# Graph attention layer, then two-step diffusion with nucleus-truncated attention and layer norm

A Trainium2 kernel in Tile, and a series of changes to it. Each change is traced through the code, then its result is given.

The first part normalizes `x`, projects it per head, and runs masked multi-head attention over 22 row tiles (21 of 128 rows, one of 20), storing `x1_d` and accumulating row and column sums of `adj`. The second part runs two steps. For each row tile, `nucleus` forms logits on the Tensor engine and bisects a threshold on the Vector engine; matmuls then produce an adjacency product, the attention product and a projection through `u_sb`. Step 0 leaves `xf_d`, `xa_d`, `y_d` and `kq_1` for step 1, which also applies the final layer norm and writes `out`. Tiles come from pools with fixed slots per tag, and the framework derives the semaphore waits that the data needs from tracked reads and writes.

## The inputs

The reference program's inputs, by name, type and shape:

~~~text
x: float32 [2708, 512]
adj: float32 [2708, 2708]
L0_gnn_W: float32 [8, 512, 64]
L0_gnn_b: float32 [8, 64]
L0_gnn_a_self: float32 [8, 64]
L0_gnn_a_neigh: float32 [8, 64]
L1_gnn_W1: float32 [512, 64]
L1_gnn_W2: float32 [64, 64]
L1_gnn_W3: float32 [512, 64]
L1_gnn_U1: float32 [2, 512, 512]
L1_gnn_U2: float32 [2, 512, 512]
L1_gnn_U3: float32 [2, 512, 512]
L1_gnn_gamma: float32 [512]
L1_gnn_beta: float32 [512]
~~~

## The kernel

This version passes the check below.

~~~python
from contextlib import ExitStack
import concourse.bass as bass
import concourse.tile as tile
from concourse import mybir
from concourse.masks import make_identity
from concourse._compat import with_exitstack
F32 = mybir.dt.float32
BF16 = mybir.dt.bfloat16
AF = mybir.ActivationFunctionType
OP = mybir.AluOpType
AX = mybir.AxisListType
PSUM = bass.MemoryType.PSUM
DRAM = bass.MemoryType.DRAM
P = 128
NEG_INF = -10000000000.0
LEAKY_ALPHA = 0.2
LN_EPS = 1e-5
P_NUC = 0.9
SEARCH_LOG2 = 4
SEARCH_STEPS = 24
@with_exitstack
def kernel_body(
    ctx: ExitStack,
    tc: tile.TileContext,
    x: bass.AP,
    adj: bass.AP,
    adj_t: bass.AP,
    w_gat: bass.AP,
    b_gat: bass.AP,
    a_self: bass.AP,
    a_neigh: bass.AP,
    w1: bass.AP,
    w2: bass.AP,
    w3: bass.AP,
    u1: bass.AP,
    u2: bass.AP,
    u3: bass.AP,
    gamma: bass.AP,
    beta: bass.AP,
    out: bass.AP,
):
    nc = tc.nc
    N, D = x.shape
    H, _, DH = w_gat.shape
    DA = w1.shape[1]
    STEPS = u1.shape[0]
    assert D == H * DH == 512 and STEPS == 2 and DA == 64
    KD = D // P
    NT = -(-N // P)
    rows = [min(P, N - i * P) for i in range(NT)]
    cols = [slice(i * P, i * P + rows[i]) for i in range(NT)]
    NFULL = N // P
    NCH = -(-N // 512)
    CW = -(-(-(-N // NCH)) // 4) * 4
    chunks = [(c, min(c + CW, N)) for c in range(0, N, CW)]
    TG = 4
    tgroups = [list(range(g, min(g + TG, NT))) for g in range(0, NT, TG)]
    SG = 6
    sgroups = [list(range(g, min(g + SG, NT))) for g in range(0, NT, SG)]
    dram = ctx.enter_context(tc.tile_pool(name="dram", bufs=1, space=DRAM))
    const = ctx.enter_context(tc.tile_pool(name="const", bufs=1))
    x1_d = dram.tile([N, D], F32, name="x1_d")
    y_d = dram.tile([N, D], F32, name="y_d")
    xf_d = dram.tile([N, D], F32, name="xf_d")
    xa_d = dram.tile([N, D], F32, name="xa_d")
    en_d = dram.tile([H, N], F32, name="en_d")
    ident = const.tile([P, P], F32, name="ident")
    make_identity(nc, ident)
    ones = const.tile([P, 1], F32, name="ones")
    nc.vector.memset(ones, 1.0)
    nhalf = const.tile([P, 1], F32, name="nhalf")
    nc.vector.memset(nhalf, -0.5)
    rsum = const.tile([P, NT], F32, name="rsum")
    csum = const.tile([P, NT], F32, name="csum")
    rinv = const.tile([P, NT], F32, name="rinv")
    cinv = const.tile([P, NT], F32, name="cinv")
    ratio = const.tile([P, NT], F32, name="ratio")
    kq_1 = const.tile([P, N], F32, name="kq_1")
    def row_bcast(ap, n):
        return bass.AP(tensor=ap.tensor, offset=ap.offset, ap=[[0, P], [1, n]])
    def layernorm(pool, src, dst, pr):
        st = pool.tile([P, 6], F32, name="ln_st")
        mv = pool.tile([P, 2], F32, name="ln_mv")
        rs = pool.tile([P, 1], F32, name="ln_rs")
        nc.vector.bn_stats(st[:pr], src)
        nc.vector.bn_aggr(mv[:pr], st[:pr])
        nc.gpsimd.tensor_scalar(rs[:pr], mv[:pr, 1:2], LN_EPS, None, op0=OP.add)
        nc.gpsimd.tensor_tensor(rs[:pr], rs[:pr], nhalf[:pr], OP.pow)
        nc.vector.tensor_scalar(dst, src, mv[:pr, 0:1], rs[:pr], op0=OP.subtract, op1=OP.mult)
    def transposed(pool, psum, src, pr, name):
        pt = psum.tile([P, KD, P], F32, name="tp")
        for k in range(KD):
            nc.tensor.transpose(pt[:, k, :pr], src[:pr, k * P:(k + 1) * P], ident[:pr, :pr])
        dst = pool.tile([P, KD, P], F32, name=name)
        nc.scalar.copy(dst[:, :, :pr], pt[:, :, :pr])
        return dst
    def transposed_group(pool, psum, src, grp, pr, engine):
        pt = psum.tile([P, TG, P], F32, name="tp")
        for i, c in enumerate(grp):
            nc.tensor.transpose(pt[:rows[c], i, :pr], src[:pr, cols[c]], ident[:pr, :pr])
        at = pool.tile([P, TG, P], F32, name="at")
        full = sum(rows[c] == P for c in grp)
        parts = [(P, 0, full)] if full else []
        if full < len(grp):
            parts.append((rows[grp[-1]], full, len(grp)))
        for r, i0, i1 in parts:
            engine(at[:r, i0:i1, :pr], pt[:r, i0:i1, :pr])
        return at
    with ExitStack() as l0:
        big = l0.enter_context(tc.tile_pool(name="l0", bufs=1))
        feats = big.tile([P, NT, D], F32, name="feats")
        es = big.tile([P, NT, H], F32, name="es")
        en_b = big.tile([P, H, N], F32, name="en_b")
        b_b = big.tile([P, D], F32, name="b_b")
        nc.sync.dma_start(out=b_b, in_=row_bcast(b_gat, D))
        with tc.tile_pool(name="l0w", bufs=1) as wp, tc.tile_pool(name="l0p", bufs=2) as pp, \
                tc.tile_pool(name="l0ps", bufs=2, space=PSUM) as ps:
            w_sb = wp.tile([P, KD, D], F32, name="w_sb")
            for k in range(KD):
                nc.sync.dma_start(
                    out=w_sb[:, k, :].rearrange("p (h d) -> p h d", h=H),
                    in_=w_gat[:, k * P:(k + 1) * P, :].rearrange("h p d -> p h d"),
                )
            as_b = wp.tile([P, D], F32, name="as_b")
            an_b = wp.tile([P, D], F32, name="an_b")
            nc.sync.dma_start(out=as_b, in_=row_bcast(a_self, D))
            nc.sync.dma_start(out=an_b, in_=row_bcast(a_neigh, D))
            en_t = wp.tile([H, N], F32, name="en_t")
            for t in range(NT):
                pr = rows[t]
                xt = pp.tile([P, D], F32, name="xt", bufs=3)
                nc.sync.dma_start(out=xt[:pr], in_=x[cols[t], :])
                h = pp.tile([P, D], F32, name="h")
                layernorm(pp, xt[:pr], h[:pr], pr)
                nc.gpsimd.tensor_scalar(h[:pr], h[:pr], 0.0, None, op0=OP.max)
                h_t = transposed(pp, ps, h, pr, "h_t")
                pf = ps.tile([P, D], F32, name="pf")
                for k in range(KD):
                    nc.tensor.matmul(pf[:pr], lhsT=h_t[:, k, :pr], rhs=w_sb[:, k, :],
                                     start=(k == 0), stop=(k == KD - 1))
                nc.scalar.copy(feats[:pr, t, :], pf[:pr])
                en = pp.tile([P, H], F32, name="en")
                for vec, dst in ((as_b, es[:pr, t, :]), (an_b, en[:pr])):
                    prod = pp.tile([P, D], F32, name="prod")
                    nc.vector.tensor_mul(prod[:pr], feats[:pr, t, :], vec[:pr])
                    nc.vector.tensor_reduce(dst, prod[:pr].rearrange("p (h d) -> p h d", h=H),
                                            axis=AX.X, op=OP.add)
                pe = ps.tile([P, P], F32, name="pe")
                nc.tensor.transpose(pe[:H, :pr], en[:pr], ident[:pr, :pr])
                nc.scalar.copy(en_t[:, cols[t]], pe[:H, :pr])
            nc.sync.dma_start(out=en_d, in_=en_t)
            for hd in range(H):
                nc.sync.dma_start(out=en_b[:, hd, :], in_=row_bcast(en_d[hd:hd + 1, :], N))
        adjp = l0.enter_context(tc.tile_pool(name="l0adj", bufs=2))
        work = l0.enter_context(tc.tile_pool(name="l0work", bufs=2))
        small = l0.enter_context(tc.tile_pool(name="l0small", bufs=3))
        ps_t = l0.enter_context(tc.tile_pool(name="l0pst", bufs=4, space=PSUM))
        ps_o = l0.enter_context(tc.tile_pool(name="l0pso", bufs=2, space=PSUM))
        ps_c = l0.enter_context(tc.tile_pool(name="l0psc", bufs=1, space=PSUM))
        pcs = ps_c.tile([P, NT], F32, name="pcs")
        for t in range(NT):
            pr = rows[t]
            mask = adjp.tile([P, N], F32, name="mask")
            nc.sync.dma_start(out=mask[:pr], in_=adj[cols[t], :])
            xt = work.tile([P, D], F32, name="xt0")
            nc.sync.dma_start(out=xt[:pr], in_=x[cols[t], :])
            nc.scalar.activation(mask[:pr], mask[:pr], AF.Copy, accum_out=rsum[:pr, t:t + 1])
            for j in range(NT):
                nc.tensor.matmul(pcs[:rows[j], j:j + 1], lhsT=mask[:pr, cols[j]], rhs=ones[:pr],
                                 start=(t == 0 and j == 0), stop=(t == NT - 1 and j == NT - 1),
                                 skip_group_check=True)
            nc.vector.tensor_scalar(mask[:pr], mask[:pr], 1.0, -NEG_INF, op0=OP.subtract, op1=OP.mult)
            den = small.tile([P, H], F32, name="den")
            po = ps_o.tile([P, D], F32, name="po")
            for hd in range(H):
                e = work.tile([P, N], F32, name="e")
                nc.scalar.activation(e[:pr], en_b[:pr, hd, :], AF.Identity, bias=es[:pr, t, hd:hd + 1])
                nc.vector.scalar_tensor_tensor(e[:pr], e[:pr], LEAKY_ALPHA, e[:pr],
                                               op0=OP.mult, op1=OP.max)
                mx = small.tile([P, 1], F32, name="mx")
                nc.vector.tensor_tensor_reduce(e[:pr], e[:pr], mask[:pr], 1.0, -3.0e38,
                                               OP.add, OP.max, accum_out=mx[:pr])
                nmx = small.tile([P, 1], F32, name="nmx")
                nc.gpsimd.tensor_scalar(nmx[:pr], mx[:pr], -1.0, None, op0=OP.mult)
                nc.scalar.activation(e[:pr], e[:pr], AF.Exp, bias=nmx[:pr],
                                     accum_out=den[:pr, hd:hd + 1])
                for g, grp in enumerate(tgroups):
                    at = transposed_group(small, ps_t, e, grp, pr,
                                          nc.vector.tensor_copy if g % 3 == 2 else nc.scalar.copy)
                    for i, c in enumerate(grp):
                        nc.tensor.matmul(po[:pr, hd * DH:(hd + 1) * DH], lhsT=at[:rows[c], i, :pr],
                                         rhs=feats[:rows[c], c, hd * DH:(hd + 1) * DH],
                                         start=(c == 0), stop=(c == NT - 1))
            rden = small.tile([P, H], F32, name="rden")
            nc.vector.reciprocal(rden[:pr], den[:pr])
            o = work.tile([P, D], F32, name="o")
            nc.vector.tensor_mul(o[:pr].rearrange("p (h d) -> p h d", h=H),
                                 po[:pr].rearrange("p (h d) -> p h d", h=H),
                                 rden[:pr].unsqueeze(2).to_broadcast([pr, H, DH]))
            nc.gpsimd.tensor_add(o[:pr], o[:pr], b_b[:pr])
            nc.vector.scalar_tensor_tensor(o[:pr], o[:pr], 0.0, xt[:pr], op0=OP.max, op1=OP.add)
            nc.gpsimd.dma_start(out=x1_d[cols[t], :], in_=o[:pr])
        if NFULL:
            nc.vector.tensor_copy(csum[:, :NFULL], pcs[:, :NFULL])
        if NFULL < NT:
            nc.vector.tensor_copy(csum[:rows[-1], NFULL:], pcs[:rows[-1], NFULL:])
    for r, c0, c1 in [(P, 0, NFULL), (rows[-1], NFULL, NT)]:
        if c0 == c1:
            continue
        s = (slice(0, r), slice(c0, c1))
        for v, inv in ((rsum, rinv), (csum, cinv)):
            nc.vector.tensor_scalar(v[s], v[s], 1.0, 1e-12, op0=OP.add, op1=OP.max)
            nc.vector.reciprocal(inv[s], v[s])
        nc.vector.tensor_mul(ratio[s], cinv[s], rsum[s])
    w1_sb = const.tile([P, KD, DA], F32, name="w1_sb")
    w3_sb = const.tile([P, KD, DA], F32, name="w3_sb")
    w2_sb = const.tile([DA, DA], F32, name="w2_sb")
    nc.sync.dma_start(out=w1_sb, in_=w1.rearrange("(k p) a -> p k a", p=P))
    nc.sync.dma_start(out=w3_sb, in_=w3.rearrange("(k p) a -> p k a", p=P))
    nc.sync.dma_start(out=w2_sb, in_=w2)
    def project(pool, psum, v_t, t, dst):
        pr = rows[t]
        pk = psum.tile([P, P], F32, name="tp")
        for k in range(KD):
            nc.tensor.matmul(pk[:DA, :pr], lhsT=w3_sb[:, k, :], rhs=v_t[:, k, :pr],
                             start=(k == 0), stop=(k == KD - 1))
        nc.scalar.copy(dst[:DA, cols[t]], pk[:DA, :pr])
        pq = psum.tile([P, P], F32, name="tp")
        for k in range(KD):
            nc.tensor.matmul(pq[:DA, :pr], lhsT=w1_sb[:, k, :], rhs=v_t[:, k, :pr],
                             start=(k == 0), stop=(k == KD - 1))
        q = pool.tile([DA, P], F32, name="q_t")
        nc.scalar.copy(q[:, :pr], pq[:DA, :pr])
        pq2 = psum.tile([P, P], F32, name="tp")
        nc.tensor.matmul(pq2[:DA, :pr], lhsT=w2_sb, rhs=q[:, :pr], start=True, stop=True)
        nc.scalar.copy(dst[DA:2 * DA, cols[t]], pq2[:DA, :pr])
    def nucleus(pools, t, kq_s):
        wide, small, ps_l = pools
        pr = rows[t]
        q = small.tile([DA, P], F32, name="q2")
        nc.scalar.copy(q[:, :pr], kq_s[DA:2 * DA, cols[t]])
        y = wide.tile([P, N], F32, name="y", bufs=wide_bufs["y"])
        for c0, c1 in chunks:
            pl = ps_l.tile([P, CW], F32, name="pl")
            nc.tensor.matmul(pl[:pr, :c1 - c0], lhsT=q[:, :pr], rhs=kq_s[:DA, c0:c1],
                             start=True, stop=True)
            nc.scalar.copy(y[:pr, c0:c1], pl[:pr, :c1 - c0])
        nmx = small.tile([P, 1], F32, name="nmx1")
        nc.vector.tensor_reduce(nmx[:pr], y[:pr], axis=AX.X, op=OP.max, negate=True)
        nc.scalar.activation(y[:pr], y[:pr], AF.Identity, bias=nmx[:pr])
        p = wide.tile([P, N + 1], F32, name="p", bufs=wide_bufs["p"])
        total = small.tile([P, 1], F32, name="total")
        nc.scalar.activation(p[:pr, :N], y[:pr], AF.Exp, accum_out=total[:pr])
        thr = small.tile([P, 1], F32, name="thr")
        nc.vector.tensor_scalar(thr[:pr], total[:pr], P_NUC, None, op0=OP.mult)
        mid = small.tile([P, 1], F32, name="mid")
        nc.vector.memset(mid[:pr], -(2.0 ** (SEARCH_LOG2 - 1)))
        mass = small.tile([P, 1], F32, name="mass")
        d = small.tile([P, 1], F32, name="d")
        for i in range(SEARCH_STEPS):
            junk = wide.tile([P, N], BF16, name="junk")
            nc.vector.scalar_tensor_tensor(junk[:pr], y[:pr], mid[:pr], p[:pr, :N],
                                           op0=OP.is_gt, op1=OP.mult, accum_out=mass[:pr])
            full = 2.0 ** (SEARCH_LOG2 - 1 - i)
            down = full if i == SEARCH_STEPS - 1 else full / 2
            nc.vector.tensor_scalar(d[:pr], mass[:pr], thr[:pr], full, op0=OP.is_ge, op1=OP.mult)
            nc.vector.scalar_tensor_tensor(mid[:pr], mid[:pr], down, d[:pr],
                                           op0=OP.subtract, op1=OP.add)
        hi = small.tile([P, 1], F32, name="hi")
        nc.vector.tensor_scalar(hi[:pr], mid[:pr], 2.0 ** (SEARCH_LOG2 - SEARCH_STEPS), None, op0=OP.add)
        keep = wide.tile([P, N], F32, name="keep", bufs=wide_bufs["keep"])
        above = small.tile([P, 1], F32, name="above")
        nc.vector.scalar_tensor_tensor(keep[:pr], y[:pr], hi[:pr], p[:pr, :N],
                                       op0=OP.is_gt, op1=OP.mult, accum_out=above[:pr])
        nc.vector.scalar_tensor_tensor(y[:pr], y[:pr], mid[:pr], p[:pr, :N], op0=OP.is_gt, op1=OP.mult)
        nc.gpsimd.tensor_sub(y[:pr], y[:pr], keep[:pr])
        nc.vector.tensor_copy(p[:pr, 0:1], above[:pr])
        nc.vector.tensor_tensor_scan(p[:pr, 1:N + 1], y[:pr], y[:pr], above[:pr], OP.add, OP.bypass)
        nc.vector.scalar_tensor_tensor(y[:pr], p[:pr, :N], thr[:pr], y[:pr], op0=OP.is_lt, op1=OP.mult)
        den = small.tile([P, 1], F32, name="den1")
        nc.vector.scalar_tensor_tensor(keep[:pr], keep[:pr], 1.0, y[:pr],
                                       op0=OP.mult, op1=OP.add, accum_out=den[:pr])
        rden = small.tile([P, 1], F32, name="rden1")
        nc.vector.reciprocal(rden[:pr], den[:pr])
        return keep, rden
    def load_adj(pool, grp, t):
        a = pool.tile([P, SG, P], F32, name="adj_c")
        full = sum(rows[c] == P for c in grp)
        if full:
            nc.sync.dma_start(
                out=a[:, :full, :rows[t]],
                in_=adj_t[grp[0] * P:(grp[0] + full) * P, cols[t]].rearrange("(c p) n -> p c n", p=P),
            )
        if full < len(grp):
            c = grp[-1]
            nc.sync.dma_start(out=a[:rows[c], full, :rows[t]], in_=adj_t[cols[c], cols[t]])
        return a
    for s in range(STEPS):
        last = s == STEPS - 1
        with ExitStack() as st:
            big = st.enter_context(tc.tile_pool(name=f"s{s}big", bufs=1))
            wide = st.enter_context(tc.tile_pool(name=f"s{s}wide", bufs=1))
            adjp = st.enter_context(tc.tile_pool(name=f"s{s}adj", bufs=2))
            work = st.enter_context(tc.tile_pool(name=f"s{s}work", bufs=1))
            trp = st.enter_context(tc.tile_pool(name=f"s{s}tr", bufs=2))
            small = st.enter_context(tc.tile_pool(name=f"s{s}small", bufs=2))
            ps_t = st.enter_context(tc.tile_pool(name=f"s{s}pst", bufs=2, space=PSUM))
            ps_l = st.enter_context(tc.tile_pool(name=f"s{s}psl", bufs=2, space=PSUM))
            ps_a = st.enter_context(tc.tile_pool(name=f"s{s}psa", bufs=1, space=PSUM))
            wide_bufs = {"y": 1, "p": 1, "keep": 1} if last else {"y": 2, "p": 2, "keep": 1}
            u_sb = big.tile([P, 3, KD, D], F32, name="u_sb")
            for i, u in enumerate((u1, u2, u3)):
                nc.sync.dma_start(out=u_sb[:, i], in_=u[s].rearrange("(k p) e -> p k e", p=P))
            va = big.tile([P, NT, D], F32, name="va")
            if not last:
                vf, kq_s = va, big.tile([P, N], F32, name="kq_0")
                for t in range(NT):
                    pr = rows[t]
                    x1 = work.tile([P, D], F32, name="x1", bufs=3)
                    nc.sync.dma_start(out=x1[:pr], in_=x1_d[cols[t], :])
                    layernorm(small, x1[:pr], va[:pr, t, :], pr)
                    nc.gpsimd.tensor_scalar(va[:pr, t, :], va[:pr, t, :], 0.0, None, op0=OP.max)
                    v_t = transposed(trp, ps_t, va[:, t, :], pr, "v_t")
                    project(small, ps_t, v_t, t, kq_s)
            else:
                kq_s = kq_1
                vf = big.tile([P, NT, D], F32, name="vf")
                for t in range(NT):
                    nc.sync.dma_start(out=vf[:rows[t], t, :], in_=xf_d[cols[t], :])
                    nc.sync.dma_start(out=va[:rows[t], t, :], in_=xa_d[cols[t], :])
                g_b = big.tile([P, D], F32, name="g_b")
                be_b = big.tile([P, D], F32, name="be_b")
                nc.sync.dma_start(out=g_b, in_=row_bcast(gamma, D))
                nc.sync.dma_start(out=be_b, in_=row_bcast(beta, D))
            for t in range(NT):
                pr = rows[t]
                keep, rden = nucleus((wide, small, ps_l), t, kq_s)
                pf = ps_a.tile([P, D], F32, name="pf")
                pb = ps_a.tile([P, D], F32, name="pb") if last else None
                for grp in sgroups:
                    a = load_adj(adjp, grp, t)
                    for i, c in enumerate(grp):
                        nc.tensor.matmul(pf[:pr], lhsT=a[:rows[c], i, :pr], rhs=vf[:rows[c], c, :],
                                         start=(c == 0), stop=(c == NT - 1))
                    if last:
                        ab = adjp.tile([P, SG, P], F32, name="adj_b")
                        full = sum(rows[c] == P for c in grp)
                        for r, i0, i1 in ((P, 0, full), (rows[grp[-1]], full, len(grp))):
                            if i0 < i1:
                                nc.gpsimd.tensor_mul(
                                    ab[:r, i0:i1, :pr], a[:r, i0:i1, :pr],
                                    ratio[:r, grp[i0]:grp[i0] + i1 - i0].unsqueeze(2)
                                    .to_broadcast([r, i1 - i0, pr]))
                        for i, c in enumerate(grp):
                            nc.tensor.matmul(pb[:pr], lhsT=ab[:rows[c], i, :pr], rhs=vf[:rows[c], c, :],
                                             start=(c == 0), stop=(c == NT - 1))
                xf = work.tile([P, D], F32, name="xf")
                xb = work.tile([P, D], F32, name="xb")
                nc.vector.tensor_add(xf[:pr], pf[:pr], vf[:pr, t, :])
                if last:
                    nc.vector.scalar_tensor_tensor(xb[:pr], vf[:pr, t, :], ratio[:pr, t:t + 1], pb[:pr],
                                                   op0=OP.mult, op1=OP.add)
                    nc.scalar.activation(xb[:pr], xb[:pr], AF.Copy, scale=cinv[:pr, t:t + 1])
                else:
                    nc.scalar.activation(xb[:pr], xf[:pr], AF.Copy, scale=cinv[:pr, t:t + 1])
                nc.scalar.activation(xf[:pr], xf[:pr], AF.Copy, scale=rinv[:pr, t:t + 1])
                if not last:
                    nc.gpsimd.dma_start(out=xf_d[cols[t], :], in_=xf[:pr])
                pa = ps_a.tile([P, D], F32, name="pa")
                for grp in tgroups:
                    at = transposed_group(trp, ps_t, keep, grp, pr, nc.scalar.copy)
                    for i, c in enumerate(grp):
                        nc.tensor.matmul(pa[:pr], lhsT=at[:rows[c], i, :pr], rhs=va[:rows[c], c, :],
                                         start=(c == 0), stop=(c == NT - 1))
                xa = work.tile([P, D], F32, name="xa")
                nc.scalar.activation(xa[:pr], pa[:pr], AF.Copy, scale=rden[:pr])
                if not last:
                    nc.gpsimd.dma_start(out=xa_d[cols[t], :], in_=xa[:pr])
                pz = ps_a.tile([P, D], F32, name="pz")
                for i, v in enumerate((xf, xb, xa)):
                    v_t = transposed(trp, ps_t, v, pr, "v_t")
                    for k in range(KD):
                        nc.tensor.matmul(pz[:pr], lhsT=v_t[:, k, :pr], rhs=u_sb[:, i, k, :],
                                         start=(i == 0 and k == 0), stop=(i == 2 and k == KD - 1))
                    if i == 2 and not last:
                        project(small, ps_t, v_t, t, kq_1)
                y = work.tile([P, D], F32, name="yo", bufs=2)
                if not last:
                    nc.vector.tensor_add(y[:pr], pz[:pr], va[:pr, t, :])
                    nc.gpsimd.dma_start(out=y_d[cols[t], :], in_=y[:pr])
                    continue
                y0 = work.tile([P, D], F32, name="y0", bufs=1)
                nc.sync.dma_start(out=y0[:pr], in_=y_d[cols[t], :])
                x1 = work.tile([P, D], F32, name="x1", bufs=1)
                nc.sync.dma_start(out=x1[:pr], in_=x1_d[cols[t], :])
                nc.vector.tensor_add(y0[:pr], pz[:pr], y0[:pr])
                layernorm(small, y0[:pr], y[:pr], pr)
                nc.gpsimd.tensor_mul(y[:pr], y[:pr], g_b[:pr])
                nc.gpsimd.tensor_add(y[:pr], y[:pr], be_b[:pr])
                nc.gpsimd.tensor_add(y[:pr], y[:pr], x1[:pr])
                nc.gpsimd.dma_start(out=out[cols[t], :], in_=y[:pr])
_INS = ['x', 'adj', 'adj_t', 'L0_gnn_W', 'L0_gnn_b', 'L0_gnn_a_self', 'L0_gnn_a_neigh',
        'L1_gnn_W1', 'L1_gnn_W2', 'L1_gnn_W3', 'L1_gnn_U1', 'L1_gnn_U2', 'L1_gnn_U3',
        'L1_gnn_gamma', 'L1_gnn_beta']
_OUTS = [((2708, 512), 'float32')]
def kernel(**inputs):
    import numpy as _np
    import concourse.bacc as _bacc
    import concourse.tile as _tile
    from concourse import mybir as _mybir
    from concourse.bass_utils import run_bass_kernel_spmd as _run
    nc = _bacc.Bacc("TRN2", target_bir_lowering=False, num_devices=1)
    arrays, args = {}, []
    for name in _INS:
        a = _np.asarray(inputs['adj']).T if name == 'adj_t' else inputs[name]
        a = _np.ascontiguousarray(a)
        arrays[f"in_{name}_dram"] = a
        args.append(nc.dram_tensor(f"in_{name}_dram", a.shape, _mybir.dt.from_np(a.dtype), kind="ExternalInput").ap())
    for i, (shape, dtype) in enumerate(_OUTS):
        dt = _mybir.dt.from_np(_np.dtype(dtype))
        args.append(nc.dram_tensor(f"out_{i}_dram", shape, dt, kind="ExternalOutput").ap())
    with _tile.TileContext(nc) as tc:
        kernel_body(tc, *args)
    r = _run(nc, [arrays], core_ids=[0])
    got = tuple(r.results[0][f"out_{i}_dram"] for i in range(len(_OUTS)))
    return got[0]
~~~

## The check

Each version is built for the chip and then run in the instruction-level simulator with its race detector on. The run must end, and the outputs must be finite and agree with the reference within bounds. A version can fail by a data race (a PSUM bank conflict among them), a semaphore race, a deadlock, NaN or inf, wrong values, a read of memory that it has not written, or a refusal by the build. The simulator fills memory that was never written with NaN and refuses most reads of bytes that still belong to an earlier tile. Tile gives a tile its slot at its first write; tiles of one tag take their slots in the order in which the code first writes them, while other ready work may be reordered; a deadlock over slots is found when the kernel is built.

## Change 1, to the kernel above

~~~diff
--- before.py
+++ after.py
@@ -5,7 +5,6 @@
 from concourse.masks import make_identity
 from concourse._compat import with_exitstack
 F32 = mybir.dt.float32
-BF16 = mybir.dt.bfloat16
 AF = mybir.ActivationFunctionType
 OP = mybir.AluOpType
 AX = mybir.AxisListType
@@ -55,7 +54,7 @@
     chunks = [(c, min(c + CW, N)) for c in range(0, N, CW)]
     TG = 4
     tgroups = [list(range(g, min(g + TG, NT))) for g in range(0, NT, TG)]
-    SG = 6
+    SG = 4
     sgroups = [list(range(g, min(g + SG, NT))) for g in range(0, NT, SG)]
     dram = ctx.enter_context(tc.tile_pool(name="dram", bufs=1, space=DRAM))
     const = ctx.enter_context(tc.tile_pool(name="const", bufs=1))
@@ -235,11 +234,11 @@
         nc.tensor.matmul(pq2[:DA, :pr], lhsT=w2_sb, rhs=q[:, :pr], start=True, stop=True)
         nc.scalar.copy(dst[DA:2 * DA, cols[t]], pq2[:DA, :pr])
     def nucleus(pools, t, kq_s):
-        wide, small, ps_l = pools
+        wide, small, ps_l, ahead = pools
         pr = rows[t]
         q = small.tile([DA, P], F32, name="q2")
         nc.scalar.copy(q[:, :pr], kq_s[DA:2 * DA, cols[t]])
-        y = wide.tile([P, N], F32, name="y", bufs=wide_bufs["y"])
+        y = wide.tile([P, N], F32, name="y", bufs=2)
         for c0, c1 in chunks:
             pl = ps_l.tile([P, CW], F32, name="pl")
             nc.tensor.matmul(pl[:pr, :c1 - c0], lhsT=q[:, :pr], rhs=kq_s[:DA, c0:c1],
@@ -248,18 +247,18 @@
         nmx = small.tile([P, 1], F32, name="nmx1")
         nc.vector.tensor_reduce(nmx[:pr], y[:pr], axis=AX.X, op=OP.max, negate=True)
         nc.scalar.activation(y[:pr], y[:pr], AF.Identity, bias=nmx[:pr])
-        p = wide.tile([P, N + 1], F32, name="p", bufs=wide_bufs["p"])
+        p = wide.tile([P, N + 1], F32, name="p", bufs=ahead)
         total = small.tile([P, 1], F32, name="total")
         nc.scalar.activation(p[:pr, :N], y[:pr], AF.Exp, accum_out=total[:pr])
         thr = small.tile([P, 1], F32, name="thr")
         nc.vector.tensor_scalar(thr[:pr], total[:pr], P_NUC, None, op0=OP.mult)
+        keep = wide.tile([P, N], F32, name="keep")
         mid = small.tile([P, 1], F32, name="mid")
         nc.vector.memset(mid[:pr], -(2.0 ** (SEARCH_LOG2 - 1)))
         mass = small.tile([P, 1], F32, name="mass")
         d = small.tile([P, 1], F32, name="d")
         for i in range(SEARCH_STEPS):
-            junk = wide.tile([P, N], BF16, name="junk")
-            nc.vector.scalar_tensor_tensor(junk[:pr], y[:pr], mid[:pr], p[:pr, :N],
+            nc.vector.scalar_tensor_tensor(keep[:pr], y[:pr], mid[:pr], p[:pr, :N],
                                            op0=OP.is_gt, op1=OP.mult, accum_out=mass[:pr])
             full = 2.0 ** (SEARCH_LOG2 - 1 - i)
             down = full if i == SEARCH_STEPS - 1 else full / 2
@@ -268,7 +267,6 @@
                                            op0=OP.subtract, op1=OP.add)
         hi = small.tile([P, 1], F32, name="hi")
         nc.vector.tensor_scalar(hi[:pr], mid[:pr], 2.0 ** (SEARCH_LOG2 - SEARCH_STEPS), None, op0=OP.add)
-        keep = wide.tile([P, N], F32, name="keep", bufs=wide_bufs["keep"])
         above = small.tile([P, 1], F32, name="above")
         nc.vector.scalar_tensor_tensor(keep[:pr], y[:pr], hi[:pr], p[:pr, :N],
                                        op0=OP.is_gt, op1=OP.mult, accum_out=above[:pr])
@@ -334,7 +332,7 @@
                 nc.sync.dma_start(out=be_b, in_=row_bcast(beta, D))
             for t in range(NT):
                 pr = rows[t]
-                keep, rden = nucleus((wide, small, ps_l), t, kq_s)
+                keep, rden = nucleus((wide, small, ps_l, 1 if last else 2), t, kq_s)
                 pf = ps_a.tile([P, D], F32, name="pf")
                 pb = ps_a.tile([P, D], F32, name="pb") if last else None
                 for grp in sgroups:
@@ -384,17 +382,16 @@
                                          start=(i == 0 and k == 0), stop=(i == 2 and k == KD - 1))
                     if i == 2 and not last:
                         project(small, ps_t, v_t, t, kq_1)
-                y = work.tile([P, D], F32, name="yo", bufs=2)
+                y = work.tile([P, D], F32, name="yo")
                 if not last:
                     nc.vector.tensor_add(y[:pr], pz[:pr], va[:pr, t, :])
                     nc.gpsimd.dma_start(out=y_d[cols[t], :], in_=y[:pr])
                     continue
-                y0 = work.tile([P, D], F32, name="y0", bufs=1)
-                nc.sync.dma_start(out=y0[:pr], in_=y_d[cols[t], :])
-                x1 = work.tile([P, D], F32, name="x1", bufs=1)
+                nc.sync.dma_start(out=y[:pr], in_=y_d[cols[t], :])
+                x1 = work.tile([P, D], F32, name="x1")
                 nc.sync.dma_start(out=x1[:pr], in_=x1_d[cols[t], :])
-                nc.vector.tensor_add(y0[:pr], pz[:pr], y0[:pr])
-                layernorm(small, y0[:pr], y[:pr], pr)
+                nc.vector.tensor_add(y[:pr], pz[:pr], y[:pr])
+                layernorm(small, y[:pr], y[:pr], pr)
                 nc.gpsimd.tensor_mul(y[:pr], y[:pr], g_b[:pr])
                 nc.gpsimd.tensor_add(y[:pr], y[:pr], be_b[:pr])
                 nc.gpsimd.tensor_add(y[:pr], y[:pr], x1[:pr])
~~~

The search writes its masked product into `keep` instead of a BF16 `junk` tile, `SG` becomes 4, `y` gets two buffers in the last step as well, and the output tail works in one `yo` tile. Two things are to be checked: whether the last step's pools fit in SBUF with `y` at two buffers, and whether `keep` holds only the `hi`-masked values when `y[:pr]` subtracts it.

Counted in bytes per partition, tiles rounded up to 32, the last step holds `const` 14,208 and `big` 118,784 (`u_sb` 24,576, `va` and `vf` 45,056 each, `g_b` and `be_b` 2,048 each). `wide` has two `y`, one `p` since `ahead` is 1, and one `keep`, each 10,848: 43,392. `adjp` at `SG = 4` takes 8,192, `work` five tiles or 10,240, `trp` 8,192, `small` 1,856. The sum is 204,864. The Trainium skill's page "SBUF — State Buffer" leaves about 208 KiB, 212,992 bytes, so the pools fit.

All 24 search passes write `keep[:pr]` on Vector, and only `mass[:pr]` is used from them. The statement with `hi[:pr]` then overwrites all N columns of `keep[:pr]`. `nc.gpsimd.tensor_sub(y[:pr], y[:pr], keep[:pr])` reads the tile after that tracked write, so it subtracts the `hi`-masked values only.

The single `keep` slot is released after the transposes feeding `pa`; these need nothing from the next row tile, so no circle forms. The in-place `layernorm` reads `y[:pr]` for the last time in the instruction that overwrites it, at the same positions, so its values hold.

Verdict: it passes the check.

Result: the version passed the check.

## Change 2, to the kernel above

~~~diff
--- before.py
+++ after.py
@@ -384,17 +384,16 @@
                                          start=(i == 0 and k == 0), stop=(i == 2 and k == KD - 1))
                     if i == 2 and not last:
                         project(small, ps_t, v_t, t, kq_1)
-                y = work.tile([P, D], F32, name="yo", bufs=2)
+                y = work.tile([P, D], F32, name="yo")
                 if not last:
                     nc.vector.tensor_add(y[:pr], pz[:pr], va[:pr, t, :])
                     nc.gpsimd.dma_start(out=y_d[cols[t], :], in_=y[:pr])
                     continue
-                y0 = work.tile([P, D], F32, name="y0", bufs=1)
-                nc.sync.dma_start(out=y0[:pr], in_=y_d[cols[t], :])
-                x1 = work.tile([P, D], F32, name="x1", bufs=1)
+                nc.sync.dma_start(out=y[:pr], in_=y_d[cols[t], :])
+                x1 = work.tile([P, D], F32, name="x1")
                 nc.sync.dma_start(out=x1[:pr], in_=x1_d[cols[t], :])
-                nc.vector.tensor_add(y0[:pr], pz[:pr], y0[:pr])
-                layernorm(small, y0[:pr], y[:pr], pr)
+                nc.vector.tensor_add(y[:pr], pz[:pr], y[:pr])
+                layernorm(small, y[:pr], y[:pr], pr)
                 nc.gpsimd.tensor_mul(y[:pr], y[:pr], g_b[:pr])
                 nc.gpsimd.tensor_add(y[:pr], y[:pr], be_b[:pr])
                 nc.gpsimd.tensor_add(y[:pr], y[:pr], x1[:pr])
~~~

The output tail drops `y0`, loads `y_d` straight into a single-buffered `yo` tile, and normalizes that tile in place. Two things are to be checked: whether `layernorm` gives the same result when `src` and `dst` are both `y[:pr]`, and whether each tile's load of `y` from `y_d` waits until the previous tile's store to `out` has read the only `yo` slot.

`layernorm` reads `src` twice. `nc.vector.bn_stats(st[:pr], src)` puts the statistics into `ln_st`, and `ln_mv` and `ln_rs` are derived from that tile, not from `src`. Only the closing `nc.vector.tensor_scalar(dst, src, mv[:pr, 0:1], rs[:pr], op0=OP.subtract, op1=OP.mult)` writes `dst`. With both equal to `y[:pr]`, source and destination patterns coincide exactly, so every element is replaced at its own position by a value made from itself, `mv` and `rs`. The un-normalized sum has no later reader, so working in place gives the same values.

`yo` takes its count from `work`, which has `bufs=1`: one slot. Its first write in the last step is the `nc.sync` load from `y_d`. The slot's release depends on every accessor of the previous `yo`, including `nc.gpsimd.dma_start(out=out[cols[t], :], in_=y[:pr])`, so the load waits until that store has completed. The store needs its own row tile's `pz`, `y_d` and `x1_d` data and the constant `nhalf`, `g_b` and `be_b`, nothing behind the waiting load, so the wait is always met.

Verdict: it passes the check.

Result: the version passed the check.

## Change 3, on top of change 1

~~~diff
--- before.py
+++ after.py
@@ -305,7 +305,6 @@
             ps_t = st.enter_context(tc.tile_pool(name=f"s{s}pst", bufs=2, space=PSUM))
             ps_l = st.enter_context(tc.tile_pool(name=f"s{s}psl", bufs=2, space=PSUM))
             ps_a = st.enter_context(tc.tile_pool(name=f"s{s}psa", bufs=1, space=PSUM))
-            wide_bufs = {"y": 1, "p": 1, "keep": 1} if last else {"y": 2, "p": 2, "keep": 1}
             u_sb = big.tile([P, 3, KD, D], F32, name="u_sb")
             for i, u in enumerate((u1, u2, u3)):
                 nc.sync.dma_start(out=u_sb[:, i], in_=u[s].rearrange("(k p) e -> p k e", p=P))
@@ -382,16 +381,17 @@
                                          start=(i == 0 and k == 0), stop=(i == 2 and k == KD - 1))
                     if i == 2 and not last:
                         project(small, ps_t, v_t, t, kq_1)
-                y = work.tile([P, D], F32, name="yo")
+                y = work.tile([P, D], F32, name="yo", bufs=2)
                 if not last:
                     nc.vector.tensor_add(y[:pr], pz[:pr], va[:pr, t, :])
                     nc.gpsimd.dma_start(out=y_d[cols[t], :], in_=y[:pr])
                     continue
-                nc.sync.dma_start(out=y[:pr], in_=y_d[cols[t], :])
-                x1 = work.tile([P, D], F32, name="x1")
+                y0 = work.tile([P, D], F32, name="y0", bufs=1)
+                nc.sync.dma_start(out=y0[:pr], in_=y_d[cols[t], :])
+                x1 = work.tile([P, D], F32, name="x1", bufs=1)
                 nc.sync.dma_start(out=x1[:pr], in_=x1_d[cols[t], :])
-                nc.vector.tensor_add(y[:pr], pz[:pr], y[:pr])
-                layernorm(small, y[:pr], y[:pr], pr)
+                nc.vector.tensor_add(y0[:pr], pz[:pr], y0[:pr])
+                layernorm(small, y0[:pr], y[:pr], pr)
                 nc.gpsimd.tensor_mul(y[:pr], y[:pr], g_b[:pr])
                 nc.gpsimd.tensor_add(y[:pr], y[:pr], be_b[:pr])
                 nc.gpsimd.tensor_add(y[:pr], y[:pr], x1[:pr])
~~~

The unused-looking `wide_bufs` line is removed, and the output tail again uses a separate `y0` tile with `yo` at two buffers. Two things are to be checked: whether the last step's pools fit in SBUF with `y0` and the second `yo` buffer added to two `y` buffers, and whether every `wide.tile` call in `nucleus` takes its buffer count from something other than `wide_bufs`.

In the last step `work` now holds `xf`, `xb`, `xa`, `y0`, `x1` and two `yo`: seven tiles of 2,048 bytes per partition, 14,336. The other pools are `const` 14,208, `big` 118,784, `wide` 43,392 (two `y`, one `p`, one `keep` of 10,848), `adjp` 8,192 at `SG = 4`, `trp` 8,192 and `small` 1,856. Together that is 208,960 bytes. The Trainium skill's page "SBUF — State Buffer" gives 224 KiB less 16 KiB of descriptor scratch, 212,992 bytes, so about 4,000 remain and the pools fit.

`nucleus` calls `wide.tile` three times. `y` has the literal `bufs=2`; `p` has `bufs=ahead`, passed in as `1 if last else 2`; `keep = wide.tile([P, N], F32, name="keep")` gives no count and takes the pool's `bufs=1`. The search writes into `keep`, so no fourth tile is drawn from `wide`. The deleted name therefore has no reader, and every count is still defined.

In the tail, `y0` has one slot, last read by the `layernorm` of its own row tile, so the next load into it waits only on earlier work.

Verdict: it passes the check.

Result: the version passed the check.

## Change 4, on top of change 3

~~~diff
--- before.py
+++ after.py
@@ -5,6 +5,7 @@
 from concourse.masks import make_identity
 from concourse._compat import with_exitstack
 F32 = mybir.dt.float32
+BF16 = mybir.dt.bfloat16
 AF = mybir.ActivationFunctionType
 OP = mybir.AluOpType
 AX = mybir.AxisListType
@@ -54,7 +55,7 @@
     chunks = [(c, min(c + CW, N)) for c in range(0, N, CW)]
     TG = 4
     tgroups = [list(range(g, min(g + TG, NT))) for g in range(0, NT, TG)]
-    SG = 4
+    SG = 6
     sgroups = [list(range(g, min(g + SG, NT))) for g in range(0, NT, SG)]
     dram = ctx.enter_context(tc.tile_pool(name="dram", bufs=1, space=DRAM))
     const = ctx.enter_context(tc.tile_pool(name="const", bufs=1))
~~~

The constant `BF16` is defined again and `SG` goes from 4 to 6, so `adj_c` and `adj_b` hold six blocks each. Two things are to be checked: whether the last step's pools fit in SBUF with both double-buffered tags at the larger size, and whether `load_adj` fills every block of `a` that the matmuls read in the shorter final group of `sgroups`.

The last step opens its SBUF pools in the order `big`, `wide`, `adjp`, `work`, `trp`, `small`, above `const`. In bytes per partition, `const` takes 14,208, `big` 118,784, and `wide` 43,392 for two `y`, one `p` and one `keep`. At `SG = 6` each adjacency tile is 3,072, and two tags with two slots make `adjp` 12,288. `work` takes 14,336 and `trp` 8,192, bringing the total to 211,200. `small` needs 1,856: two `q2` of 512, and thirteen 32-byte tags twice. That reaches 213,056. The Trainium skill's page "SBUF — State Buffer" leaves about 224 KiB minus 16 KiB, 212,992 bytes, which is at least 64 too few for `small`.

The final group of `sgroups` has blocks 18 to 21. `full` is 3, so the first load fills `a[:, :full, :rows[t]]`, and the second fills 20 rows of block 3. The matmuls read `a[:rows[c], i, :pr]`, exactly those rows, so the loads are complete.

Allocation breaks at the last SBUF pool of the last step, before any instruction can run.

Verdict: the build refuses it.

Result: the version was refused by the build.

~~~text
ValueError: Not enough space for pool "s1small" with 1.8125 kb per partition, max_allocated=0 in MemoryType.SB. There was 1.59375 kb per partition left
  Pool allocated at kernel.py:305
  line 421, in kernel: kernel_body(tc, *args)
~~~
